# A change to a kernel

A Trainium2 kernel in raw Bass. Each change is traced through the code before it is run; then its result is given, and at the end why.

## The inputs

The reference program's inputs, by name, type and shape:

~~~text
x: float32 [64, 64, 512]
itok_B_0_7: int32 [64]
itok_B_0_6: int32 [64]
L0_cond_weights: float32 [8, 64, 64]
L0_ffn_w_gate_up: float32 [4096, 512]
L0_ffn_w_proj: float32 [512, 2048]
L1_cond_W: float32 [512, 512]
L1_cond_A: float32 [8, 16, 512]
L1_cond_Bm: float32 [8, 512, 16]
L1_cond_scalings: float32 [8]
L1_ffn_router_w: float32 [4096, 512]
L1_ffn_router_b: float32 [4096]
L1_ffn_expert_w: float32 [8, 512, 512]
L1_ffn_expert_b: float32 [8, 512]
~~~

## The kernel

This version passes the check below. Parts that the changes do not touch are left out, as marked.

~~~python
from contextlib import ExitStack
import concourse.bass as bass
from concourse import mybir
F32 = mybir.dt.float32
F32R = mybir.dt.float32r
BF16 = mybir.dt.bfloat16
I32 = mybir.dt.int32
U16 = mybir.dt.uint16
ALU = mybir.AluOpType
ACT = mybir.ActivationFunctionType
AX = mybir.AxisListType
P = 128
D = 512
DC = D // P
NB_SAMPLES = 64
C = 64
T = NB_SAMPLES * C
BLK = 512
SUB = BLK // P
NBLK = T // BLK
SPB = BLK // C
HID = 4 * D
HC = HID // P
GROUP = 64
E = 8
RANK = 16
NT = T // P
PT = 8
KT = 12
KD = 2
EPS = 1.1920928955078125e-07
SCALE_FLOOR = 1.0011717677116394e-08
UW = 2 * D
UNITS = [u for j in range(HC) for u in ([("up", j), ("down", j // 2)] if j % 2 == 0 else [("up", j)])]
NU = len(UNITS)
def units_of(j):
    return [k for k, u in enumerate(UNITS) if u == ("up", j) or (j % 2 == 0 and u == ("down", j // 2))]
FRONT_AT = {1: ("t0",), 2: ("t1",), 3: ("xa",), 5: ("h0",), 7: ("h1",)}
def names_in_order(first):
    mix = ["mix0", "mix1"]
    if first:
# ... lines 42 to 52 left out
FIRST = names_in_order(True)
REST = names_in_order(False)
TAIL = ["ss", "t0", "t1", "xa", "h0", "h1"]
# ... lines 56 to 67 left out
def build(nc, x, idx7, idx6, cond_w, w_ffn, WcT, AT, Bt, scal, rwT, rb, ewT, eb, out):
    h_dram = nc.dram_tensor("h_scratch", (NT, P, DC, 2, P), F32, kind="Internal").ap()
    lead_dram = nc.dram_tensor("lead_scratch", (NT, P, D), F32, kind="Internal").ap()
    code_dram = nc.dram_tensor("code_scratch", (NT, P, 2 * D), BF16, kind="Internal").ap()
    x1_dram = nc.dram_tensor("x1_scratch", (T, D), F32, kind="Internal").ap()
    root = ExitStack()
    with root:
        def sb(name, shape, dt, ctx=root):
            return ctx.enter_context(nc.sbuf_tensor(name, shape, dt))
        def pb(name, shape, ctx=root, dt=F32):
            return ctx.enter_context(nc.psum_tensor(name, shape, dt))
        def sem(name):
            return root.enter_context(nc.semaphore(name))
        ident = sb("ident", [P, P], F32)
# ... lines 82 to 136 left out
        p2 = ExitStack()
        HO = D // 2
        bias_sb = sb("bias_sb", [P, 2, E, HO], F32, p2)
        wts = sb("wts", [P, 2, 2, D], F32, p2)
        pow_id = sb("pow_id", [P, E, P], BF16, p2)
        one_col = sb("one_col", [P, 1], F32, p2)
        lead_in = sb("lead_in", [P, 2, D], F32, p2)
        code_in = sb("code_in", [P, 2, 2, D], BF16, p2)
        c_ring = sb("c_ring", [P, 4, E], F32, p2)
        p3 = ExitStack()
        eb_sb = sb("eb_sb", [P, E, D], F32, p3)
        acc = sb("acc", [P, 2, D], F32, p3)
# ... lines 149 to 151 left out
        L = sb("L", [P, 2, E, HO], F32, p2)
# ... lines 153 to 156 left out
        m2 = sb("m2", [P, HO], F32, p2)
        lead = sb("lead", [P, 2, D], F32, p2)
        sgn = sb("sgn", [P, 2, E * HO], BF16, p2)
        slot_code = sb("slot_code", [P, 2, 2, D], U16, p2)
        digits = sb("digits", [P, 2, HO], F32, p2)
        plane = [pb(f"plane{s}", [P, 2, HO], p2) for s in range(4)]
        spare = [pb(f"spare{s}", [P, 2, HO], p2) for s in range(2)]
        code = [pb(f"code{s}", [P, 2, HO], p2) for s in range(2)]
        p2.close()
        p3 = ExitStack()
        ex = [pb(f"ex{s}", [P, D], p3) for s in range(E)]
# ... lines 168 to 211 left out
        b_const = sem("b_const")
# ... lines 213 to 215 left out
        evac = sem("evac")
        tour = sem("tour")
        lead_ready = sem("lead_ready")
        spilled = sem("spilled")
        signs = sem("signs")
        code_done = sem("code_done")
        code_read = sem("code_read")
        dec = sem("dec")
        eraw_in = [sem(f"eraw_in{e}") for e in range(E)]
        ehi = sem("ehi")
        elo = sem("elo")
        eb_in = sem("eb_in")
# ... lines 228 to 230 left out
        spill_in = [sem("spill_in0"), sem("spill_in1")]
        summed = sem("summed")
# ... lines 233 to 237 left out
        A_USES = len(FIRST) + (NBLK - 1) * len(REST) + len(TAIL)
        def l1_use(l, name):
            return use(l + 1, name)
        def act_halves(i, k):
            if isinstance(i, int) and i == 0:
                return k
            return 2 + (i - 1) * 6 + k
        def l1_halves(l, k):
            if isinstance(l, int) and l == NBLK - 1:
                return 2 + (NBLK - 1) * 6 + k
            return act_halves(l + 1, 2 + k)
        XB = x.rearrange("(i s p) t -> i p s t", s=SUB, p=P)
        X1B = x1_dram.rearrange("(i s p) t -> i p s t", s=SUB, p=P)
        HB = h_dram.rearrange("(i s) p c v k -> i c v p s k", s=SUB)
        HT = h_dram.rearrange("n p c v k -> n p (c v k)")
        OT = out.rearrange("(n p) d -> n p d", p=P)
        X1T = x1_dram.rearrange("(n p) d -> n p d", p=P)
        RWT = rwT.rearrange("(c p) (e o) -> e p c o", p=P, o=D)
        EWT = ewT.rearrange("(c p) (e o) -> e p c o", p=P, o=D)
        def one(ap, i):
            if isinstance(i, int):
                return ap[i]
            names = " ".join("abcdef"[:len(ap.shape) - 1])
            return ap[bass.ds(i, 1)].rearrange(f"z {names} -> (z a) {names[2:]}"
                                               .replace("(z a)", "(z a)"))
        @block.sync
        def _(sp):
# ... lines 265 to 270 left out
            def load_h(n, u):
                sp.dma_start(hb[:, u, :, :, :].bitcast(F32).rearrange("p c v k -> p (c v k)"), one(HT, n)).then_inc(hb_in[u], 16)
            sp.dma_start(subject_i[:, :], idx7).then_inc(subject_in, 16)
            for k in range(NU):
# ... lines 275 to 277 left out
                if k == 2:
                    sp.dma_start(x_mix[:, :, :], one(XB, 0)).then_inc(xmix_in, 16)
                    sp.dma_start(hid[:, 0, :].rearrange("p (c n) -> p c n", c=DC),
                                 AT.rearrange("(c p) n -> p c n", p=P)).then_inc(raw_small, 16)
# ... lines 282 to 288 left out
            sp.wait_ge(w_lo_ready, 3)
            sp.dma_start(x_res[:, :, :], one(XB, 0)).then_inc(xres_in, 16)
            with sp.Fori(1, NBLK) as i:
                mixed = sp.snap(use(i - 1, "mix1")[0] + 1)
                sp.wait_ge(drained, mixed)
                sp.dma_start(x_mix[:, :, :], one(XB, i)).then_inc(xmix_in, 16)
                gather_mix(i)
            sp.wait_ge(drained, use(NBLK - 1, f"gu{HC - 1}")[0] + 1)
# ... lines 297 to 303 left out
                    load_h(1, 1)
                if e == 5:
                    sp.wait_ge(h_stored, (NBLK - 1) * 128 + 64)
            def spill(n, u):
                sp.dma_start(one(lead_dram, n), lead[:, u, :]).then_inc(spilled, 16)
                sp.dma_start(one(code_dram, n), slot_code[:, u, :, :].bitcast(BF16).rearrange("p a n -> p (a n)")).then_inc(spilled, 16)
            def load_choices(n, u):
                sp.dma_start(lead_in[:, u, :], one(lead_dram, n)).then_inc(spill_in[u], 16)
                sp.dma_start(code_in[:, u, :, :].rearrange("p a n -> p (a n)"), one(code_dram, n)).then_inc(spill_in[u], 16)
            for u in range(2):
                sp.wait_ge(plane_filled, (u + 1) * PT)
                load_h(2 + u, u)
                sp.wait_ge(code_read, (u + 1) * 2)
                spill(u, u)
            sp.wait_ge(spilled, 64)
            load_choices(0, 0)
            load_choices(1, 1)
            with sp.Fori(1, NT // 2 - 1) as m:
                left = [sp.snap(m * (2 * PT) + (u + 1) * PT) for u in range(2)]
                chosen = [sp.snap(m * 4 + (u + 1) * 2) for u in range(2)]
                for u in range(2):
                    sp.wait_ge(plane_filled, left[u])
                    load_h(m * 2 + (2 + u), u)
                    sp.wait_ge(code_read, chosen[u])
                    spill(m * 2 + u, u)
            sp.wait_ge(plane_filled, (NT - 1) * PT)
            load_h(0, 0)
            for b in range(4):
                sp.wait_ge(plane_filled, (NT - 1) * PT + 4 + (b + 1))
                for e in (2 * b, 2 * b + 1):
                    sp.dma_start(eraw[:, e, :, :], EWT[e]).then_inc(eraw_in[e], 16)
                if b == 2:
                    sp.wait_ge(code_read, 2 * (NT - 1))
                    spill(NT - 2, 0)
            load_h(1, 1)
            sp.wait_ge(code_read, 2 * NT)
            sp.dma_start(xin[:, 0, :], X1T[0]).then_inc(x1_in[0], 16)
            sp.dma_start(eb_sb[:, :, :], eb).then_inc(eb_in, 16)
            sp.dma_start(xin[:, 1, :], X1T[1]).then_inc(x1_in[1], 16)
            load_choices(2, 0)
            spill(NT - 1, 1)
            def ahead(n, u, wait):
                if isinstance(n, int) and n == 0:
                    sp.wait_ge(bias_step, 1)
                else:
                    sp.wait_ge(exp_step, wait)
                sp.dma_start(xin[:, u, :], one(X1T, n + 2)).then_inc(x1_in[u], 16)
            def ahead_choices(n, u, wait):
                sp.wait_ge(summed, wait)
                load_choices(n + 3, 1 - u)
            for u in range(2):
                ahead(u, u, u * E + 1)
                ahead_choices(u, u, (u + 2) * E)
            with sp.Fori(1, NT // 2 - 2) as m:
                waits = [[sp.snap(m * (2 * E) + (u * E + k)) for k in (1, 2 * E)] for u in range(2)]
                for u in range(2):
                    ahead(m * 2 + u, u, waits[u][0])
                    ahead_choices(m * 2 + u, u, waits[u][1])
            sp.wait_ge(spilled, 32 * NT)
            for n in range(NT - 4, NT - 2):
                ahead(n, n % 2, n * E + 1)
                if n + 3 < NT:
                    ahead_choices(n, n % 2, (n + 2) * E)
            for u in range(2):
                sp.wait_ge(out_done[u], 16 * (NT // 2))
        @block.gpsimd
        def _(pool):
            nc.gpsimd.iota(adapter_i[:, :], pattern=[[0, 1]], base=0, channel_multiplier=1).then_inc(consts, 1)
            nc.gpsimd.memset(ident[:, :], 0.0).then_inc(ident_ready, 1)
            pool.wait_ge(ident_ready, 1)
            nc.gpsimd.affine_select(out=ident[:, :], in_=ident[:, :], compare_op=ALU.not_equal, fill=1.0,
# ... lines 375 to 377 left out
            def power(i):
                pool.wait_ge(drained, use(i + 1, "ss")[0] + 1)
                if not (isinstance(i, int) and i == 0):
                    pool.wait_ge(x1_ready, i * SUB)
                nc.gpsimd.tensor_tensor(inv[:, :], var[:, :], minus_half[:, :], ALU.pow).then_inc(inv_ready, 1)
# ... lines 383 to 387 left out
        def _(act):
# ... lines 389 to 435 left out
            def adapt(l):
                act.wait_ge(xa_masked, l + 1)
                nc.scalar.activation(xa_hi[:, :], xa[:, :], ACT.Copy).then_inc(xa_hi_ready, 1)
# ... lines 439 to 444 left out
            def send_h(l, u):
                n, s = l1_use(l, f"h{u}")
                act.wait_ge(drained, n + 1)
                for b in range(2):
                    for v in range(2):
                        dst = HB[l, 2 * u + b, v] if isinstance(l, int) else \
                            HB[bass.ds(l, 1), 2 * u + b, v].rearrange("z p s k -> (z p) s k")
                        act.dma_start(dst, ht[:, b, v, :].bitcast(F32).rearrange("p (s k) -> p s k", k=P))\
                            .then_inc(h_stored, 16)
            def store_h(l, u):
                copy_h(l, u)
                send_h(l, u)
            def store_x1(i):
                act.wait_ge(x1_ready, (i + 1) * SUB)
                act.dma_start(one(X1B, i), x_res[:, :, :]).then_inc(x1_stored, 16)
# ... lines 460 to 491 left out
            def split_router(e):
                act.wait_ge(rraw_in[e], 16)
                nc.scalar.activation(rw_hi[:, e, :, :], rraw[:, e, :, :], ACT.Copy).then_inc(rhi, 1)
# ... lines 495 to 507 left out
            send_h(NBLK - 1, 1)
            for e in range(5, E):
                split_router(e)
            act.wait_ge(b_const, 1)
            act.wait_ge(braw_in, 16)
            def seed(s, b):
                nc.scalar.activation(plane[b][:, :, :], bias_sb[:, s, 2 * b:2 * b + 2, :], ACT.Copy).then_inc(seeded, 1)
            def evacuate(n, s, planes=range(4)):
                for b in planes:
                    act.wait_ge(plane_filled, n * PT + (4 * s + b + 1))
                    nc.scalar.activation(L[:, s, 2 * b:2 * b + 2, :], plane[b][:, :, :], ACT.Copy).then_inc(evac, 1)
                    if not (isinstance(n, int) and n == NT - 1 and s == 1):
                        act.wait_ge(evac, n * PT + (4 * s + b + 1))
                        seed(1 - s, b)
            def stand(n, s):
                act.wait_ge(tour, n * (2 * KT) + (s + 1) * KT)
                if not isinstance(n, int) or n * 2 + s > 1:
                    act.wait_ge(code_done, n * 2 + (s - 1))
                flat = L[:, s, :, :].rearrange("p e n -> p (e n)")
                nc.scalar.activation(sgn[:, s, :], flat, ACT.Sign).then_inc(signs, 1)
                act.wait_ge(signs, n * 4 + (2 * s + 1))
                nc.scalar.activation(sgn[:, s, :], sgn[:, s, :], ACT.Relu, scale=255.0, bias=one_col[:, :]).then_inc(signs, 1)
            def router(n, u):
                evacuate(n, 0)
                if not (isinstance(n, int) and n == 0):
                    stand(n - 1, 1)
                evacuate(n, 1)
                stand(n, 0)
            def weigh(n, u, trip):
                act.wait_ge(spill_in[u], trip * 32 + 32)
                if not (isinstance(n, int) and n < 2):
                    act.wait_ge(summed, n * E - E)
                nc.scalar.activation(wts[:, u, 0, :], lead_in[:, u, :], ACT.Sigmoid).then_inc(w_ready, 1)
                nc.scalar.activation(wts[:, u, 1, :], lead_in[:, u, :], ACT.Sigmoid, scale=-1.0).then_inc(w_ready, 1)
            act.wait_ge(drained, A_USES - 1)
            seed(0, 0)
# ... lines 544 to 548 left out
            router(0, 0)
            router(1, 1)
            router(2, 0)
            with act.Fori(1, NT // 2 - 3) as m:
                router(m * 2 + 1, 1)
                router(m * 2 + 2, 0)
            weigh(0, 0, 0)
            weigh(1, 1, 0)
            for n in range(NT - 5, NT - 1):
                router(n, n % 2)
            def split_expert(e):
                act.wait_ge(eraw_in[e], 16)
                nc.scalar.activation(ew_hi[:, e, :, :], eraw[:, e, :, :], ACT.Copy).then_inc(ehi, 1)
# ... lines 562 to 575 left out
            def store(n, u):
                act.wait_ge(exp_step, n * E + E)
                act.dma_start(one(OT, n), res[:, u, :]).then_inc(out_done[u], 16)
            def load_h(n, u):
                act.dma_start(hb[:, u, :, :, :].bitcast(F32).rearrange("p c v k -> p (c v k)"), one(HT, n)).then_inc(hb_in[u], 16)
            def seed_expert(n, e):
                act.wait_ge(exp_step, n * E + (e + 1))
                nc.scalar.activation(ex[e][:, :], eb_sb[:, e, :], ACT.Copy).then_inc(ex_seeded, 1)
# ... lines 584 to 596 left out
        def _(dve):
# ... lines 598 to 666 left out
            def hidden(i, j):
                product(i, j)
                low_and_squares(i, j)
# ... lines 670 to 686 left out
            def adapt(l):
                n, s = l1_use(l, "xa")
                dve.wait_ge(filled, n + 1)
                if isinstance(l, int):
                    m = lmask[:, l * SPB:(l + 1) * SPB]
                else:
                    m = lmask[:, bass.ds(l * SPB, SPB)]
                nc.vector.tensor_tensor(xa[:, :].rearrange("p (b c) -> p b c", c=C),
                                        slot[s % 2][:, 0, :].rearrange("p (b c) -> p b c", c=C),
                                        m.unsqueeze(2).to_broadcast([P, SPB, C]), ALU.mult).then_inc(xa_masked, 1)
                dve.wait_ge(xa_hi_ready, l + 1)
                nc.vector.tensor_tensor(xa_lo[:, :], xa[:, :], xa_hi[:, :].bitcast(F32), ALU.subtract).then_inc(drained, 1)
            def split_h(l, u):
                n, s = l1_use(l, f"h{u}")
                dve.wait_ge(act_half, l1_halves(l, 2 + u) + 1)
                nc.vector.tensor_tensor(ht[:, :, 1, :], slot[s % 2][:, :, :], ht[:, :, 0, :].bitcast(F32),
                                        ALU.subtract).then_inc(drained, 1)
# ... lines 704 to 728 left out
            def split_router(e):
                dve.wait_ge(rhi, e + 1)
                nc.vector.tensor_tensor(rw_lo[:, e, :, :], rraw[:, e, :, :], rw_hi[:, e, :, :].bitcast(F32),
                                        ALU.subtract).then_inc(rlo, 1)
            finish(NBLK - 1)
            turn(NBLK - 1, 0)
            turn(NBLK - 1, 1)
            split_router(0)
            split_router(1)
            adapt(NBLK - 1)
            split_router(2)
            nc.vector.memset(one_col[:, :], 1.0).then_inc(b_const, 1)
            for e in range(E):
                nc.vector.tensor_scalar(pow_id[:, e, :], ident[:, :], float(2 ** (E - e)), None, ALU.mult).then_inc(b_const, 1)
            split_h(NBLK - 1, 0)
            split_router(3)
            split_h(NBLK - 1, 1)
# ... lines 746 to 748 left out
            tt = nc.vector.tensor_tensor
            FIELD = 0x7F800000
            FOLD = 0x7B80
            def highest(chosen):
                nc.vector.tensor_scalar(digits[:, 0, :].bitcast(I32), chosen.bitcast(I32), FIELD, None,
                                        ALU.bitwise_and).then_inc(dec, 1)
            def others(chosen):
                tt(digits[:, 1, :], chosen, digits[:, 0, :], ALU.subtract).then_inc(dec, 1)
            def keep(u, s):
                upper = digits[:, :, :].bitcast(U16).rearrange("p a (n b) -> p a n b", b=2)[:, :, :, 1]
                nc.vector.tensor_scalar(slot_code[:, u, :, s * HO:(s + 1) * HO], upper, FOLD, None,
                                        ALU.bitwise_and).then_inc(code_read, 1)
            def half(n, s, u, decode=True):
                cnt = [0]
                def step(ins):
                    ins.then_inc(tour, 1)
                    cnt[0] += 1
                def after(k):
                    dve.wait_ge(tour, n * (2 * KT) + (s * KT + k))
                ps = 1 - s
                pu = u if s == 1 else 1 - u
                do = slice(ps * HO, (ps + 1) * HO)
                chosen = code[ps][:, 0, :]
                def before(k):
                    return n * (2 * KD) + ((s - 1) * KD + k)
                dve.wait_ge(evac, n * PT + 4 * (s + 1))
                step(tt(top4[:, :, :], L[:, s, 0:4, :], L[:, s, 4:8, :], ALU.max))
                step(tt(low4[:, :, :], L[:, s, 0:4, :], L[:, s, 4:8, :], ALU.min))
                after(1)
                step(tt(top2[:, :, :], top4[:, 0:2, :], top4[:, 2:4, :], ALU.max))
                after(2)
                step(tt(low4[:, 0:2, :], low4[:, 0:2, :], low4[:, 2:4, :], ALU.max))
                step(tt(top4[:, 0:2, :], top4[:, 0:2, :], top4[:, 2:4, :], ALU.min))
                after(3)
                step(tt(m1[:, :], top2[:, 0, :], top2[:, 1, :], ALU.max))
                after(5)
                step(tt(low4[:, 0:2, :], low4[:, 0:2, :], top4[:, 0:2, :], ALU.max))
                step(tt(m2[:, :], top2[:, 0, :], top2[:, 1, :], ALU.min))
                after(7)
                step(tt(low4[:, 0, :], low4[:, 0, :], low4[:, 1, :], ALU.max))
                if decode:
                    dve.wait_ge(code_done, n * 2 + s)
                    highest(chosen)
                after(9)
                step(tt(m2[:, :], m2[:, :], low4[:, 0, :], ALU.max))
                if decode:
                    dve.wait_ge(dec, before(1))
                    others(chosen)
                after(10)
                step(tt(L[:, s, 0:4, :], L[:, s, 0:4, :], m2[:, :].unsqueeze(1).to_broadcast([P, 4, HO]), ALU.subtract))
                step(tt(L[:, s, 4:8, :], L[:, s, 4:8, :], m2[:, :].unsqueeze(1).to_broadcast([P, 4, HO]), ALU.subtract))
                assert cnt[0] == KT
                if s == 0 and not (isinstance(n, int) and n < 2):
                    dve.wait_ge(spilled, n * 32 - 32)
                tt(lead[:, u, s * HO:(s + 1) * HO], m1[:, :], m2[:, :], ALU.subtract).then_inc(lead_ready, 1)
                if decode:
                    if s == 1 and not (isinstance(n, int) and n < 2):
                        dve.wait_ge(spilled, n * 32 - 32)
                    dve.wait_ge(dec, before(KD))
                    dve.wait_ge(lead_ready, n * 2 + (s + 1))
                    keep(pu, ps)
            def decode_last():
                k = (2 * NT - 1) * KD
                dve.wait_ge(code_done, 2 * NT)
                highest(code[1][:, 0, :])
                dve.wait_ge(dec, k + 1)
                others(code[1][:, 0, :])
                dve.wait_ge(dec, k + 2)
                keep(1, 1)
            def router(n, u):
                half(n, 0, u)
                half(n, 1, u)
            def total(n, e, k):
                if e == 0:
                    dve.wait_ge(w_ready, n * 2 + 2)
                if not (isinstance(n, int) and n == 0 and e == 0):
                    dve.wait_ge(summed, n * E + e)
                nc.vector.scalar_tensor_tensor(
                    lead_in[:, k % 2, :].bitcast(BF16).rearrange("p (a n) -> p a n", a=2), code_in[:, k % 2, :, :], float(2 ** (E - e)), wts[:, k % 2, :, :],
                    ALU.is_equal, ALU.mult, accum_out=c_ring[:, k, e:e + 1]).then_inc(summed, 1)
            half(0, 0, 0, decode=False)
            half(0, 1, 0)
            router(1, 1)
            router(2, 0)
            with dve.Fori(1, NT // 2 - 3) as m:
                router(m * 2 + 1, 1)
                router(m * 2 + 2, 0)
            sums = [(n, e) for n in range(2) for e in range(E)]
            for n in range(NT - 5, NT):
                for s in range(2 if n < NT - 1 else 1):
                    half(n, s, n % 2)
                    for t, e in sums[:2]:
                        total(t, e, t)
                    del sums[:2]
            def split_expert(e):
                dve.wait_ge(ehi, e + 1)
                nc.vector.tensor_tensor(ew_lo[:, e, :, :], eraw[:, e, :, :], ew_hi[:, e, :, :].bitcast(F32),
                                        ALU.subtract).then_inc(elo, 1)
            for e in range(3):
                split_expert(e)
            half(NT - 1, 1, 1)
            split_expert(3)
            split_expert(4)
            decode_last()
            for e in range(5, E):
                split_expert(e)
            def bias(n, e, k, trip):
                u = k % 2
                if e == 0:
                    dve.wait_ge(x1_in[u], trip * 16)
                    dve.wait_ge(summed, n * E + E)
                else:
                    dve.wait_ge(bias_step, n * E + e)
                nc.vector.scalar_tensor_tensor(acc[:, u, :], eb_sb[:, e, :], c_ring[:, k, e:e + 1],
                                               (xin if e == 0 else acc)[:, u, :], ALU.mult, ALU.add).then_inc(bias_step, 1)
            def expert(n, e, k, trip):
                u = k % 2
                base = acc
                if e != 0:
                    dve.wait_ge(exp_step, n * E + e)
                elif isinstance(n, int) and n == 0:
                    dve.wait_ge(bias_step, E)
                else:
                    dve.wait_ge(x1_in[u], (trip + 1) * 16)
                    dve.wait_ge(summed, n * E + E)
                    base = xin
                dve.wait_ge(ex_filled, n * E + (e + 1))
                if e == E - 1 and not (isinstance(n, int) and n < 2):
                    dve.wait_ge(out_done[u], trip * 16)
                nc.vector.scalar_tensor_tensor((res if e == E - 1 else acc)[:, u, :], ex[e][:, :], c_ring[:, k, e:e + 1],
                                               base[:, u, :], ALU.mult, ALU.add).then_inc(exp_step, 1)
            def tile(n, k, pair):
                for e in range(E):
                    expert(n, e, k, pair)
                    if not isinstance(n, int) or n + 2 < NT:
                        total(n + 2, e, (k + 2) % 4)
            dve.wait_ge(eb_in, 16)
            for e in range(E):
                bias(0, e, 0, 1)
# ... lines 888 to 895 left out
        def _(pe):
            mm = nc.tensor.matmul
            def take(n):
                if not (isinstance(n, int) and n < 2):
                    pe.wait_ge(drained, n - 1)
            def mix(i):
                pe.wait_ge(xmix_in, (i + 1) * 16)
                pe.wait_ge(mixw_in, (i + 1) * (16 * SPB))
                for u in range(2):
                    n, s = use(i, f"mix{u}")
                    take(n)
                    for b in range(2):
                        c = 2 * u + b
                        for k in range(SUB):
                            last = mm(slot[s % 2][:, b, k * P:(k + 1) * P], x_mix[:, k, c * P:(c + 1) * P], mixw[:, k, :],
                                      start=True, stop=True)
                    last.then_inc(filled, 1)
            def quant(k):
                n, s = use(0, f"q{k}")
                take(n)
                pe.wait_ge(q_in, 2 * k + 1)
                for b in range(2):
                    last = mm(slot[s % 2][:, b, :], group_mean[:, :], q_mag[:, k % 3, b * D:(b + 1) * D], start=True, stop=True)
                last.then_inc(filled, 1)
# ... lines 920 to 959 left out
            def adapt(l):
                n, s = l1_use(l, "xa")
                take(n)
                pe.wait_ge(drained, l1_use(l, "t1")[0] + 1)
                prods = [(w, y, c) for c in range(DC) for w, y in ((a_hi, x1t_hi), (a_hi, x1t_lo), (a_lo, x1t_hi))]
                for q, (w, y, c) in enumerate(prods):
                    last = mm(slot[s % 2][:, 0, :], w[:, c, :], y[:, c, :], start=(q == 0), stop=(q == len(prods) - 1))
                last.then_inc(filled, 1)
            def linear(l, u):
                n, s = l1_use(l, f"h{u}")
                take(n)
                for b in range(2):
                    o = slice((2 * u + b) * P, (2 * u + b + 1) * P)
                    q = 0
                    for c in range(DC):
                        for w, y in ((wc_hi, x1t_hi), (wc_hi, x1t_lo), (wc_lo, x1t_hi)):
                            mm(slot[s % 2][:, b, :], w[:, c, o], y[:, c, :], start=(q == 0), stop=False)
                            q += 1
                    if u == 0 and b == 0:
                        pe.wait_ge(drained, l1_use(l, "xa")[0] + 1)
                    mm(slot[s % 2][:, b, :], b_hi[:, o], xa_hi[:, :], start=False, stop=False)
                    mm(slot[s % 2][:, b, :], b_hi[:, o], xa_lo[:, :], start=False, stop=False)
                    last = mm(slot[s % 2][:, b, :], b_lo[:, o], xa_hi[:, :], start=False, stop=True)
                last.then_inc(filled, 1)
# ... lines 984 to 986 left out
            mix(0)
            pe.wait_ge(ident_ready, 2)
            for j in range(HC):
                gu(0, j)
# ... lines 991 to 1015 left out
            linear(NBLK - 1, 0)
            linear(NBLK - 1, 1)
            pe.wait_ge(drained, A_USES - 1)
            pe.wait_ge(b_const, 1 + E)
            def codes(n, s):
                pe.wait_ge(signs, n * 4 + (2 * s + 2))
                if not (isinstance(n, int) and n == 0):
                    pe.wait_ge(code_read, n * 2 + (s - 1))
                for e in range(E):
                    last = mm(code[s][:, 0, :], pow_id[:, e, :], sgn[:, s, e * HO:(e + 1) * HO],
                              start=(e == 0), stop=(e == E - 1))
                last.then_inc(code_done, 1)
            def router(n, u, trip, first=False):
                for s in range(2):
                    o = slice(s * HO, (s + 1) * HO)
                    for b in range(4):
                        if s == 0 and b == 0:
                            pe.wait_ge(hb_in[u], trip * 16 + 16)
                        if first and s == 0:
                            pe.wait_ge(rlo, 2 * b + 2)
                        pe.wait_ge(seeded, n * PT + (4 * s + b + 1))
                        w = slice(2 * b, 2 * b + 2)
                        for c in range(DC):
                            mm(plane[b][:, :, :], hb[:, u, c, 0, :], rw_hi[:, w, c, o], start=False, stop=False,
                               skip_group_check=True)
                            mm(plane[b][:, :, :], hb[:, u, c, 1, :], rw_hi[:, w, c, o], start=False, stop=False,
                               skip_group_check=True)
                            last = mm(plane[b][:, :, :], hb[:, u, c, 0, :], rw_lo[:, w, c, o], start=False, stop=True,
                                      skip_group_check=True)
                        last.then_inc(plane_filled, 1)
                        if b == 1 and not first:
                            codes(n - 1, s)
            router(0, 0, 0, first=True)
            router(1, 1, 0)
            router(2, 0, 1)
# ... lines 1051 to 1054 left out
            def experts(m, u, first=False):
                pe.wait_ge(hb_in[u], (m + NT // 2) * 16 + 16)
                for e in range(E):
                    if first:
                        if e < 4:
                            pe.wait_ge(evac, NT * PT - 3 + e)
                        if e == 2:
                            codes(NT - 1, 0)
                        if e == 5:
                            codes(NT - 1, 1)
                        pe.wait_ge(elo, e + 1)
                        if e == 6:
                            pe.wait_ge(code_read, 2 * NT)
                    else:
                        pe.wait_ge(ex_seeded, m * (2 * E) + (u * E - E + e + 1))
                    for c in range(DC):
                        mm(ex[e][:, :], hb[:, u, c, 0, :], ew_hi[:, e, c, :], start=(first and c == 0), stop=False,
# ... lines 1072 to 1074 left out
                        last = mm(ex[e][:, :], hb[:, u, c, 0, :], ew_lo[:, e, c, :], start=False, stop=(c == DC - 1),
                                  skip_group_check=True)
                    last.then_inc(ex_filled, 1)
            experts(0, 0, first=True)
            experts(0, 1)
# ... lines 1080 to 1082 left out
def kernel(**inputs):
# ... lines 1084 to 1106 left out
    for name, a in laid_out.items():
        a = np.ascontiguousarray(a)
        arrays[f"in_{name}"] = a
        args.append(nc.dram_tensor(f"in_{name}", a.shape, mybir.dt.from_np(a.dtype), kind="ExternalInput").ap())
    args.append(nc.dram_tensor("out_0", (T, D), F32, kind="ExternalOutput").ap())
# ... lines 1112 to 1115 left out
~~~

## The check

Each version is built for the chip and then run in the instruction-level simulator with its race detector on. The run must end, and the outputs must be finite and agree with the reference within bounds. A version can fail by a data race, a semaphore race, a deadlock, NaN or inf, wrong values, a read of memory that it has not written, or a refusal by the build. The simulator fills memory that was never written with NaN and refuses most reads of bytes that still belong to an earlier tile.

## Change 1, to the kernel above

~~~diff
--- before.py
+++ after.py
@@ -31,6 +31,7 @@
 EPS = 1.1920928955078125e-07
 SCALE_FLOOR = 1.0011717677116394e-08
 UW = 2 * D
+STEP = [128.0, 32.0, 8.0, 2.0]
 UNITS = [u for j in range(HC) for u in ([("up", j), ("down", j // 2)] if j % 2 == 0 else [("up", j)])]
 NU = len(UNITS)
 def units_of(j):
@@ -68,7 +69,7 @@
 def build(nc, x, idx7, idx6, cond_w, w_ffn, WcT, AT, Bt, scal, rwT, rb, ewT, eb, out):
     h_dram = nc.dram_tensor("h_scratch", (NT, P, DC, 2, P), F32, kind="Internal").ap()
     lead_dram = nc.dram_tensor("lead_scratch", (NT, P, D), F32, kind="Internal").ap()
-    code_dram = nc.dram_tensor("code_scratch", (NT, P, 2 * D), BF16, kind="Internal").ap()
+    code_dram = nc.dram_tensor("code_scratch", (NT, P, 4 * D), BF16, kind="Internal").ap()
     x1_dram = nc.dram_tensor("x1_scratch", (T, D), F32, kind="Internal").ap()
     root = ExitStack()
     with root:
@@ -138,10 +139,11 @@
         HO = D // 2
         bias_sb = sb("bias_sb", [P, 2, E, HO], F32, p2)
         wts = sb("wts", [P, 2, 2, D], F32, p2)
-        pow_id = sb("pow_id", [P, E, P], BF16, p2)
-        one_col = sb("one_col", [P, 1], F32, p2)
+        step_col = sb("step_col", [P, 4], F32, p2)
         lead_in = sb("lead_in", [P, 2, D], F32, p2)
         code_in = sb("code_in", [P, 2, 2, D], BF16, p2)
+        half_in = sb("half_in", [P, 2, 4, HO], U16, p2)
+        digits = sb("digits", [P, 2, D], F32, p2)
         c_ring = sb("c_ring", [P, 4, E], F32, p2)
         p3 = ExitStack()
         eb_sb = sb("eb_sb", [P, E, D], F32, p3)
@@ -157,11 +159,8 @@
         m2 = sb("m2", [P, HO], F32, p2)
         lead = sb("lead", [P, 2, D], F32, p2)
         sgn = sb("sgn", [P, 2, E * HO], BF16, p2)
-        slot_code = sb("slot_code", [P, 2, 2, D], U16, p2)
-        digits = sb("digits", [P, 2, HO], F32, p2)
+        half_code = sb("half_code", [P, 2, 4, HO], U16, p2)
         plane = [pb(f"plane{s}", [P, 2, HO], p2) for s in range(4)]
-        spare = [pb(f"spare{s}", [P, 2, HO], p2) for s in range(2)]
-        code = [pb(f"code{s}", [P, 2, HO], p2) for s in range(2)]
         p2.close()
         p3 = ExitStack()
         ex = [pb(f"ex{s}", [P, D], p3) for s in range(E)]
@@ -216,11 +215,14 @@
         evac = sem("evac")
         tour = sem("tour")
         lead_ready = sem("lead_ready")
-        spilled = sem("spilled")
+        lead_out = [sem("lead_out0"), sem("lead_out1")]
+        half_out = [sem("half_out0"), sem("half_out1")]
         signs = sem("signs")
-        code_done = sem("code_done")
-        code_read = sem("code_read")
+        placed = sem("placed")
+        joined = sem("joined")
+        half_in_done = sem("half_in_done")
         dec = sem("dec")
+        decoded = sem("decoded")
         eraw_in = [sem(f"eraw_in{e}") for e in range(E)]
         ehi = sem("ehi")
         elo = sem("elo")
@@ -304,66 +306,83 @@
                     load_h(1, 1)
                 if e == 5:
                     sp.wait_ge(h_stored, (NBLK - 1) * 128 + 64)
-            def spill(n, u):
-                sp.dma_start(one(lead_dram, n), lead[:, u, :]).then_inc(spilled, 16)
-                sp.dma_start(one(code_dram, n), slot_code[:, u, :, :].bitcast(BF16).rearrange("p a n -> p (a n)")).then_inc(spilled, 16)
-            def load_choices(n, u):
+            def spill_lead(n, u):
+                sp.dma_start(one(lead_dram, n), lead[:, u, :]).then_inc(lead_out[u], 16)
+            def spill_half(n, s):
+                sp.dma_start(one(code_dram, n)[:, s * (2 * D):(s + 1) * (2 * D)],
+                             half_code[:, s, :, :].bitcast(BF16).rearrange("p q n -> p (q n)")).then_inc(half_out[s], 16)
+            def load_lead(n, u):
                 sp.dma_start(lead_in[:, u, :], one(lead_dram, n)).then_inc(spill_in[u], 16)
-                sp.dma_start(code_in[:, u, :, :].rearrange("p a n -> p (a n)"), one(code_dram, n)).then_inc(spill_in[u], 16)
+            def load_halves(n):
+                sp.dma_start(half_in[:, :, :, :].bitcast(BF16).rearrange("p s q n -> p (s q n)"), one(code_dram, n)).then_inc(half_in_done, 16)
+            def spill(n, u, first, both, second):
+                sp.wait_ge(joined, first)
+                spill_half(n, 0)
+                sp.wait_ge(lead_ready, both)
+                spill_lead(n, u)
+                sp.wait_ge(joined, second)
+                spill_half(n, 1)
             for u in range(2):
                 sp.wait_ge(plane_filled, (u + 1) * PT)
                 load_h(2 + u, u)
-                sp.wait_ge(code_read, (u + 1) * 2)
-                spill(u, u)
-            sp.wait_ge(spilled, 64)
-            load_choices(0, 0)
-            load_choices(1, 1)
+                spill(u, u, 2 * u + 1, 2 * u + 2, 2 * u + 2)
+            for u in range(2):
+                sp.wait_ge(lead_out[u], 16)
+                load_lead(u, u)
+            for s in range(2):
+                sp.wait_ge(half_out[s], 32)
+            load_halves(0)
             with sp.Fori(1, NT // 2 - 1) as m:
                 left = [sp.snap(m * (2 * PT) + (u + 1) * PT) for u in range(2)]
-                chosen = [sp.snap(m * 4 + (u + 1) * 2) for u in range(2)]
+                marks = [[sp.snap(m * 4 + (2 * u + k)) for k in (1, 2, 2)] for u in range(2)]
                 for u in range(2):
                     sp.wait_ge(plane_filled, left[u])
                     load_h(m * 2 + (2 + u), u)
-                    sp.wait_ge(code_read, chosen[u])
-                    spill(m * 2 + u, u)
+                    spill(m * 2 + u, u, *marks[u])
             sp.wait_ge(plane_filled, (NT - 1) * PT)
             load_h(0, 0)
             for b in range(4):
                 sp.wait_ge(plane_filled, (NT - 1) * PT + 4 + (b + 1))
                 for e in (2 * b, 2 * b + 1):
                     sp.dma_start(eraw[:, e, :, :], EWT[e]).then_inc(eraw_in[e], 16)
-                if b == 2:
-                    sp.wait_ge(code_read, 2 * (NT - 1))
-                    spill(NT - 2, 0)
+                if b == 0:
+                    spill(NT - 2, 0, 2 * NT - 3, 2 * NT - 2, 2 * NT - 2)
             load_h(1, 1)
-            sp.wait_ge(code_read, 2 * NT)
+            sp.wait_ge(joined, 2 * NT)
             sp.dma_start(xin[:, 0, :], X1T[0]).then_inc(x1_in[0], 16)
             sp.dma_start(eb_sb[:, :, :], eb).then_inc(eb_in, 16)
             sp.dma_start(xin[:, 1, :], X1T[1]).then_inc(x1_in[1], 16)
-            load_choices(2, 0)
-            spill(NT - 1, 1)
+            load_lead(2, 0)
+            sp.wait_ge(decoded, 2)
+            load_halves(2)
+            spill(NT - 1, 1, 2 * NT - 1, 2 * NT, 2 * NT)
             def ahead(n, u, wait):
                 if isinstance(n, int) and n == 0:
                     sp.wait_ge(bias_step, 1)
                 else:
                     sp.wait_ge(exp_step, wait)
                 sp.dma_start(xin[:, u, :], one(X1T, n + 2)).then_inc(x1_in[u], 16)
-            def ahead_choices(n, u, wait):
+            def ahead_choices(n, u, wait, ready):
+                sp.wait_ge(decoded, ready)
+                load_halves(n + 3)
                 sp.wait_ge(summed, wait)
-                load_choices(n + 3, 1 - u)
+                load_lead(n + 3, 1 - u)
             for u in range(2):
                 ahead(u, u, u * E + 1)
-                ahead_choices(u, u, (u + 2) * E)
+                ahead_choices(u, u, (u + 2) * E, u + 3)
             with sp.Fori(1, NT // 2 - 2) as m:
                 waits = [[sp.snap(m * (2 * E) + (u * E + k)) for k in (1, 2 * E)] for u in range(2)]
+                ready = [sp.snap(m * 2 + (u + 3)) for u in range(2)]
                 for u in range(2):
                     ahead(m * 2 + u, u, waits[u][0])
-                    ahead_choices(m * 2 + u, u, waits[u][1])
-            sp.wait_ge(spilled, 32 * NT)
+                    ahead_choices(m * 2 + u, u, waits[u][1], ready[u])
+            for u in range(2):
+                sp.wait_ge(lead_out[u], 16 * (NT // 2))
+                sp.wait_ge(half_out[u], 16 * NT)
             for n in range(NT - 4, NT - 2):
                 ahead(n, n % 2, n * E + 1)
                 if n + 3 < NT:
-                    ahead_choices(n, n % 2, (n + 2) * E)
+                    ahead_choices(n, n % 2, (n + 2) * E, n + 3)
             for u in range(2):
                 sp.wait_ge(out_done[u], 16 * (NT // 2))
         @block.gpsimd
@@ -508,7 +527,7 @@
             send_h(NBLK - 1, 1)
             for e in range(5, E):
                 split_router(e)
-            act.wait_ge(b_const, 1)
+            act.wait_ge(b_const, 4)
             act.wait_ge(braw_in, 16)
             def seed(s, b):
                 nc.scalar.activation(plane[b][:, :, :], bias_sb[:, s, 2 * b:2 * b + 2, :], ACT.Copy).then_inc(seeded, 1)
@@ -522,11 +541,14 @@
             def stand(n, s):
                 act.wait_ge(tour, n * (2 * KT) + (s + 1) * KT)
                 if not isinstance(n, int) or n * 2 + s > 1:
-                    act.wait_ge(code_done, n * 2 + (s - 1))
+                    act.wait_ge(joined, n * 2 + (s - 1))
                 flat = L[:, s, :, :].rearrange("p e n -> p (e n)")
                 nc.scalar.activation(sgn[:, s, :], flat, ACT.Sign).then_inc(signs, 1)
-                act.wait_ge(signs, n * 4 + (2 * s + 1))
-                nc.scalar.activation(sgn[:, s, :], sgn[:, s, :], ACT.Relu, scale=255.0, bias=one_col[:, :]).then_inc(signs, 1)
+                act.wait_ge(signs, n * 2 + (s + 1))
+                for q in range(4):
+                    at = slice(2 * q * HO, (2 * q + 2) * HO)
+                    nc.scalar.activation(sgn[:, s, at].bitcast(U16), sgn[:, s, at], ACT.Relu,
+                                         scale=255.0 * STEP[q], bias=step_col[:, q:q + 1]).then_inc(placed, 1)
             def router(n, u):
                 evacuate(n, 0)
                 if not (isinstance(n, int) and n == 0):
@@ -534,7 +556,7 @@
                 evacuate(n, 1)
                 stand(n, 0)
             def weigh(n, u, trip):
-                act.wait_ge(spill_in[u], trip * 32 + 32)
+                act.wait_ge(spill_in[u], trip * 16 + 16)
                 if not (isinstance(n, int) and n < 2):
                     act.wait_ge(summed, n * E - E)
                 nc.scalar.activation(wts[:, u, 0, :], lead_in[:, u, :], ACT.Sigmoid).then_inc(w_ready, 1)
@@ -549,12 +571,12 @@
             router(0, 0)
             router(1, 1)
             router(2, 0)
-            with act.Fori(1, NT // 2 - 3) as m:
+            with act.Fori(1, NT // 2 - 5) as m:
                 router(m * 2 + 1, 1)
                 router(m * 2 + 2, 0)
             weigh(0, 0, 0)
             weigh(1, 1, 0)
-            for n in range(NT - 5, NT - 1):
+            for n in range(NT - 9, NT - 1):
                 router(n, n % 2)
             def split_expert(e):
                 act.wait_ge(eraw_in[e], 16)
@@ -737,9 +759,8 @@
             split_router(1)
             adapt(NBLK - 1)
             split_router(2)
-            nc.vector.memset(one_col[:, :], 1.0).then_inc(b_const, 1)
-            for e in range(E):
-                nc.vector.tensor_scalar(pow_id[:, e, :], ident[:, :], float(2 ** (E - e)), None, ALU.mult).then_inc(b_const, 1)
+            for q in range(4):
+                nc.vector.memset(step_col[:, q:q + 1], STEP[q]).then_inc(b_const, 1)
             split_h(NBLK - 1, 0)
             split_router(3)
             split_h(NBLK - 1, 1)
@@ -749,28 +770,37 @@
             tt = nc.vector.tensor_tensor
             FIELD = 0x7F800000
             FOLD = 0x7B80
-            def highest(chosen):
-                nc.vector.tensor_scalar(digits[:, 0, :].bitcast(I32), chosen.bitcast(I32), FIELD, None,
+            def join(n, s):
+                dve.wait_ge(placed, n * 8 + 4 * (s + 1))
+                if not (isinstance(n, int) and n == 0):
+                    dve.wait_ge(half_out[s], n * 16)
+                bits = sgn[:, s, :].bitcast(U16).rearrange("p (e n) -> p e n", e=E)
+                tt(half_code[:, s, :, :], bits[:, 0:4, :], bits[:, 4:8, :], ALU.bitwise_or).then_inc(joined, 1)
+            def decode(n, k):
+                u = k % 2
+                dve.wait_ge(half_in_done, n * 16 + 16)
+                tt(half_in[:, :, 0:2, :], half_in[:, :, 0:2, :], half_in[:, :, 2:4, :], ALU.bitwise_or).then_inc(dec, 1)
+                dve.wait_ge(dec, n * 4 + 1)
+                nc.vector.scalar_tensor_tensor(digits[:, 1, :].rearrange("p (s n) -> p s n", s=2), half_in[:, :, 0, :], 2.0,
+                                               half_in[:, :, 1, :], ALU.mult, ALU.add).then_inc(dec, 1)
+                dve.wait_ge(dec, n * 4 + 2)
+                nc.vector.tensor_scalar(digits[:, 0, :].bitcast(I32), digits[:, 1, :].bitcast(I32), FIELD, None,
                                         ALU.bitwise_and).then_inc(dec, 1)
-            def others(chosen):
-                tt(digits[:, 1, :], chosen, digits[:, 0, :], ALU.subtract).then_inc(dec, 1)
-            def keep(u, s):
+                dve.wait_ge(dec, n * 4 + 3)
+                tt(digits[:, 1, :], digits[:, 1, :], digits[:, 0, :], ALU.subtract).then_inc(dec, 1)
+                dve.wait_ge(dec, n * 4 + 4)
+                if not (isinstance(n, int) and n < 2):
+                    dve.wait_ge(summed, n * E - E)
                 upper = digits[:, :, :].bitcast(U16).rearrange("p a (n b) -> p a n b", b=2)[:, :, :, 1]
-                nc.vector.tensor_scalar(slot_code[:, u, :, s * HO:(s + 1) * HO], upper, FOLD, None,
-                                        ALU.bitwise_and).then_inc(code_read, 1)
-            def half(n, s, u, decode=True):
+                nc.vector.tensor_scalar(code_in[:, u, :, :].bitcast(U16), upper, FOLD, None,
+                                        ALU.bitwise_and).then_inc(decoded, 1)
+            def half(n, s, u, trip, joins=True):
                 cnt = [0]
                 def step(ins):
                     ins.then_inc(tour, 1)
                     cnt[0] += 1
                 def after(k):
                     dve.wait_ge(tour, n * (2 * KT) + (s * KT + k))
-                ps = 1 - s
-                pu = u if s == 1 else 1 - u
-                do = slice(ps * HO, (ps + 1) * HO)
-                chosen = code[ps][:, 0, :]
-                def before(k):
-                    return n * (2 * KD) + ((s - 1) * KD + k)
                 dve.wait_ge(evac, n * PT + 4 * (s + 1))
                 step(tt(top4[:, :, :], L[:, s, 0:4, :], L[:, s, 4:8, :], ALU.max))
                 step(tt(low4[:, :, :], L[:, s, 0:4, :], L[:, s, 4:8, :], ALU.min))
@@ -786,70 +816,58 @@
                 step(tt(m2[:, :], top2[:, 0, :], top2[:, 1, :], ALU.min))
                 after(7)
                 step(tt(low4[:, 0, :], low4[:, 0, :], low4[:, 1, :], ALU.max))
-                if decode:
-                    dve.wait_ge(code_done, n * 2 + s)
-                    highest(chosen)
                 after(9)
                 step(tt(m2[:, :], m2[:, :], low4[:, 0, :], ALU.max))
-                if decode:
-                    dve.wait_ge(dec, before(1))
-                    others(chosen)
+                if joins:
+                    join(n if s else n - 1, 1 - s)
                 after(10)
                 step(tt(L[:, s, 0:4, :], L[:, s, 0:4, :], m2[:, :].unsqueeze(1).to_broadcast([P, 4, HO]), ALU.subtract))
                 step(tt(L[:, s, 4:8, :], L[:, s, 4:8, :], m2[:, :].unsqueeze(1).to_broadcast([P, 4, HO]), ALU.subtract))
                 assert cnt[0] == KT
                 if s == 0 and not (isinstance(n, int) and n < 2):
-                    dve.wait_ge(spilled, n * 32 - 32)
+                    dve.wait_ge(lead_out[u], trip * 16)
                 tt(lead[:, u, s * HO:(s + 1) * HO], m1[:, :], m2[:, :], ALU.subtract).then_inc(lead_ready, 1)
-                if decode:
-                    if s == 1 and not (isinstance(n, int) and n < 2):
-                        dve.wait_ge(spilled, n * 32 - 32)
-                    dve.wait_ge(dec, before(KD))
-                    dve.wait_ge(lead_ready, n * 2 + (s + 1))
-                    keep(pu, ps)
-            def decode_last():
-                k = (2 * NT - 1) * KD
-                dve.wait_ge(code_done, 2 * NT)
-                highest(code[1][:, 0, :])
-                dve.wait_ge(dec, k + 1)
-                others(code[1][:, 0, :])
-                dve.wait_ge(dec, k + 2)
-                keep(1, 1)
-            def router(n, u):
-                half(n, 0, u)
-                half(n, 1, u)
+            def router(n, u, trip):
+                half(n, 0, u, trip)
+                half(n, 1, u, trip)
             def total(n, e, k):
                 if e == 0:
                     dve.wait_ge(w_ready, n * 2 + 2)
+                    dve.wait_ge(decoded, n + 1)
                 if not (isinstance(n, int) and n == 0 and e == 0):
                     dve.wait_ge(summed, n * E + e)
                 nc.vector.scalar_tensor_tensor(
                     lead_in[:, k % 2, :].bitcast(BF16).rearrange("p (a n) -> p a n", a=2), code_in[:, k % 2, :, :], float(2 ** (E - e)), wts[:, k % 2, :, :],
                     ALU.is_equal, ALU.mult, accum_out=c_ring[:, k, e:e + 1]).then_inc(summed, 1)
-            half(0, 0, 0, decode=False)
-            half(0, 1, 0)
-            router(1, 1)
-            router(2, 0)
-            with dve.Fori(1, NT // 2 - 3) as m:
-                router(m * 2 + 1, 1)
-                router(m * 2 + 2, 0)
-            sums = [(n, e) for n in range(2) for e in range(E)]
-            for n in range(NT - 5, NT):
+            half(0, 0, 0, 0, joins=False)
+            half(0, 1, 0, 0)
+            router(1, 1, 0)
+            router(2, 0, 1)
+            with dve.Fori(1, NT // 2 - 5) as m:
+                router(m * 2 + 1, 1, m)
+                router(m * 2 + 2, 0, m + 1)
+            early = [(n, e) for n in range(2) for e in [None] + list(range(E))]
+            for n in range(NT - 9, NT):
                 for s in range(2 if n < NT - 1 else 1):
-                    half(n, s, n % 2)
-                    for t, e in sums[:2]:
-                        total(t, e, t)
-                    del sums[:2]
+                    half(n, s, n % 2, n // 2)
+                    if early:
+                        t, e = early.pop(0)
+                        if e is None:
+                            decode(t, t)
+                        else:
+                            total(t, e, t)
+            for t, e in early:
+                total(t, e, t)
             def split_expert(e):
                 dve.wait_ge(ehi, e + 1)
                 nc.vector.tensor_tensor(ew_lo[:, e, :, :], eraw[:, e, :, :], ew_hi[:, e, :, :].bitcast(F32),
                                         ALU.subtract).then_inc(elo, 1)
             for e in range(3):
                 split_expert(e)
-            half(NT - 1, 1, 1)
+            half(NT - 1, 1, 1, NT // 2 - 1)
             split_expert(3)
             split_expert(4)
-            decode_last()
+            join(NT - 1, 1)
             for e in range(5, E):
                 split_expert(e)
             def bias(n, e, k, trip):
@@ -881,6 +899,8 @@
                 for e in range(E):
                     expert(n, e, k, pair)
                     if not isinstance(n, int) or n + 2 < NT:
+                        if e == 0:
+                            decode(n + 2, (k + 2) % 4)
                         total(n + 2, e, (k + 2) % 4)
             dve.wait_ge(eb_in, 16)
             for e in range(E):
@@ -1016,15 +1036,6 @@
             linear(NBLK - 1, 0)
             linear(NBLK - 1, 1)
             pe.wait_ge(drained, A_USES - 1)
-            pe.wait_ge(b_const, 1 + E)
-            def codes(n, s):
-                pe.wait_ge(signs, n * 4 + (2 * s + 2))
-                if not (isinstance(n, int) and n == 0):
-                    pe.wait_ge(code_read, n * 2 + (s - 1))
-                for e in range(E):
-                    last = mm(code[s][:, 0, :], pow_id[:, e, :], sgn[:, s, e * HO:(e + 1) * HO],
-                              start=(e == 0), stop=(e == E - 1))
-                last.then_inc(code_done, 1)
             def router(n, u, trip, first=False):
                 for s in range(2):
                     o = slice(s * HO, (s + 1) * HO)
@@ -1043,8 +1054,6 @@
                             last = mm(plane[b][:, :, :], hb[:, u, c, 0, :], rw_lo[:, w, c, o], start=False, stop=True,
                                       skip_group_check=True)
                         last.then_inc(plane_filled, 1)
-                        if b == 1 and not first:
-                            codes(n - 1, s)
             router(0, 0, 0, first=True)
             router(1, 1, 0)
             router(2, 0, 1)
@@ -1058,13 +1067,7 @@
                     if first:
                         if e < 4:
                             pe.wait_ge(evac, NT * PT - 3 + e)
-                        if e == 2:
-                            codes(NT - 1, 0)
-                        if e == 5:
-                            codes(NT - 1, 1)
                         pe.wait_ge(elo, e + 1)
-                        if e == 6:
-                            pe.wait_ge(code_read, 2 * NT)
                     else:
                         pe.wait_ge(ex_seeded, m * (2 * E) + (u * E - E + e + 1))
                     for c in range(DC):
~~~

### Trace

Step 1. Hunks in order.
- STEP: four constants 128, 32, 8, 2.
- `code_dram` grows to 4*D columns.
- SBUF: `pow_id` and `one_col` go. `step_col` and `half_in` arrive, `digits` doubles and moves ahead of p3, and `half_code` replaces `slot_code`.
- PSUM: `spare` and `code` go.
- Semaphores: `spilled`, `code_done` and `code_read` go. `lead_out[2]`, `half_out[2]`, `placed`, `joined`, `half_in_done` and `decoded` arrive.
- SP: `spill` and `load_choices` are split into lead and halves, and the load sequence is rewritten.
- ACT: `b_const` wait 4, `stand` writes U16 in four pieces, `weigh` counts 16 per trip, loop end is NT//2-5.
- DVE: `step_col` memsets, `join`, `decode`, a new `half` signature, the `early` list, and `decode` in `tile`.
- PE: `codes` and its waits go.

Step 2. Does the new code number equal the old one? Sign gives 1, 0 or -1. Relu of 255*STEP*x + STEP gives 256*STEP, STEP or 0. The largest is 32640+128 = 32768, which fits U16. Piece q covers experts 2q and 2q+1, so experts 0..7 carry 128,128,32,32,8,8,2,2. `join` ORs e with e+4. `decode` ORs rows 0:2 with 2:4, so row 0 holds experts 0,2,4,6 and row 1 holds 1,3,5,7. Then 2*row0 + row1 gives 256,128,64,32,16,8,4,2, which is `float(2 ** (E - e))`. The top choice is 256 times larger, so its exponents are 136..143. FOLD 0x7B80 clears exponent bit 3 and leaves 128..135. The values agree.

Step 3. Are the operands legal? The OR operands are U16 in and out. Raw bits pass unchanged in the bitwise mode, as the Trainium skill's page on DVE scalar operands and raw-bit mode states. The multiply-add reads U16 from SBUF and writes F32 of shape [P,2,HO], and the sums stay exact. The in-place Relu keeps two bytes per element. Nothing refused here.

Step 4. Space. Against `pow_id` 2048 B and the old `digits` 2048 B stand `half_in` 4096 B, the new `digits` 4096 B and 12 B more in `step_col`: net about 4108 B. Much of the allocation is in lines left out, so the total cannot be formed. PSUM shrinks.

Step 5. `b_const`: four memsets give 4, ACT waits 4, and each piece reads one column of `step_col`. The PE wait of 1+E is gone together with `codes`. Written before read.

Step 6. Can `join` and `stand` collide on `sgn`? `stand(n, s)` increments `signs` once and waits `n * 2 + (s + 1)`: 1 for (0,0), 2 for (0,1), 64 for (31,1). `placed` rises 4 per stand, and `join` waits `n * 8 + 4 * (s + 1)`. Reuse of `sgn[:, s]` waits joined `n * 2 + (s - 1)`. For (1,0) that is 1, which is join(0,0); for (3,1) it is 6, which is join(2,1). Ordered both ways.

Step 7. Does overwriting `half_code` or `lead` outrun its spill? join(n,s) waits `half_out[s]` at n*16, the n earlier spills of that half. At most one spill per semaphore is in flight, so no mixed completion can satisfy the wait. This respects the one-semaphore-per-in-flight-slot rule in the Trainium skill's DMA page. For lead, n=3 uses trip 1 and waits lead_out[1]>=16, tile 1's spill; n=4 waits lead_out[0]>=32, tiles 0 and 2. Those counts agree with the slots.

Step 8. Does SP's order stall the main stream? Tile 0: load_h(2,0), then joined>=1, lead_ready>=2, joined>=2. The last comes from join(0,1) inside half(1,0), for which tile 1 is already loaded. Tile 1 needs joined>=4 from half(2,0), and load_h(2,0) has been issued. A middle tile n needs join(n,1) in half(n+1,0), whose h was requested one tile earlier. The stream runs.

Step 9. Now the loads of `half_in`. `decode(n, k)` begins `dve.wait_ge(half_in_done, n * 16 + 16)`: decode(0) needs 16, decode(1) needs 32, decode(2) needs 48. The only increment is in `load_halves`, 16 per call. The SP calls, in order:
- `load_halves(0)` after the first two tiles' spills;
- none inside the Fori over m = 1..14;
- `load_halves(2)` after `sp.wait_ge(decoded, 2)`;
- `load_halves(n + 3)` in `ahead_choices`, starting at 3.
Is there a `load_halves(1)`? The whole SP text from the definition through the `out_done` waits is printed in this hunk, and no call with 1 stands in it. The name is local to SP, so an unseen ACT or gpsimd line cannot call it.

Step 10. Follow DVE. `early` is (0,None),(0,0)..(0,7),(1,None),(1,0)..(1,7): 18 entries, popped one per half from n = 23. Half (23,0) pops decode(0,0), whose wait of 16 is met by load_halves(0). Halves (23,1) through (27,0) pop the eight totals of tile 0. Those need w_ready>=2 from weigh(0), placed before router(23) on ACT with spill_in[0]>=16, and decoded>=1. All are met. Half (27,1) pops entry 9, decode(1,1), which waits half_in_done>=32 while the value is 16.

Step 11. Can SP raise it? SP is in its Fori around tile 27. spill(27) needs joined>=56, which is join(27,1), issued in half(28,0) after the blocked decode. Even past that, the next call sits behind joined>=64 and decoded>=2, and decoded=2 is decode(1)'s own increment. SP waits on DVE and DVE waits on SP for ever. ACT and PE then drain and stop at waits on tour, joined and seeded.

Step 12. Does something else fail before tile 27? load_halves(0) follows half_out[s]>=32 for both halves, so its DRAM bytes have landed. `digits` and `half_in` have no other writer at that time. decode(0) is chained by `dec` 1..4, and total(0,0) waits decoded>=1. The total's junk output goes to lead_in[0], ordered after the sigmoids by w_ready. On the SP side, xin and eb_sb loads come only after the hang. No race found ahead of it.

Step 13. Weighing. The arithmetic, the join chain and the spill counts hold. The space total is open but the growth is modest. One fault is certain on every schedule: half_in_done stays at 16 while decode(1,1) needs 32, and the only further load waits for that decode. The forecast is a hang near tile 27 in the simulator.

Verdict before the run: it deadlocks (chance of passing: 3 in 100).

### Result

The version deadlocked.

~~~text
DeadlockException: Deadlock detected!
simulate(): machine quiescent with 41 timeline(s) still parked — deadlock:
  core 0 I-1914: parked on SemWait { wait: SyncWait { sync_type: semaphore, id: 151, ant_name: Some("tour"), wait_mode: sem_ge_imm, wait_value: Some(684), wait_reg: None }, receive_overhead_ns: 4 }
  core 0 I-3629: parked on SemWait { wait: SyncWait { sync_type: semaphore, id: 160, ant_name: Some("half_in_done"), wait_mode: sem_ge_imm, wait_value: Some(32), wait_reg: None }, receive_overhead_ns: 7 }
  core 0 I-6402: parked on SemWait { wait: SyncWait { sync_type: semaphore, id: 146, ant_name: Some("seeded"), wait_mode: sem_ge_reg, wait_value: None, wait_reg: Some("PE_tmp_6399") }, receive_overhead_ns: 29 }
[cut]
~~~

## Trying a fix

Steps 9 to 11 found this fault. I-3629, parked on `half_in_done` at 32, is `decode(1, 1)`; no `load_halves(1)` exists. I-1914 at `tour` 684 = 28*24 + 12 is `stand(28, 0)`, downstream, as is I-6402 on `seeded`. The message is cut. Tile 1's load must follow `decoded` 1 and precede `spill(27)`.

~~~diff
--- before.py
+++ after.py
@@ -333,5 +333,5 @@
                 sp.wait_ge(half_out[s], 32)
             load_halves(0)
-            with sp.Fori(1, NT // 2 - 1) as m:
+            with sp.Fori(1, NT // 2 - 4) as m:
                 left = [sp.snap(m * (2 * PT) + (u + 1) * PT) for u in range(2)]
                 marks = [[sp.snap(m * 4 + (2 * u + k)) for k in (1, 2, 2)] for u in range(2)]
@@ -340,4 +340,10 @@
                     load_h(m * 2 + (2 + u), u)
                     spill(m * 2 + u, u, *marks[u])
+            sp.wait_ge(decoded, 1)
+            load_halves(1)
+            for n in range(NT - 8, NT - 2):
+                sp.wait_ge(plane_filled, (n + 1) * PT)
+                load_h(n + 2, n % 2)
+                spill(n, n % 2, 2 * n + 1, 2 * n + 2, 2 * n + 2)
             sp.wait_ge(plane_filled, (NT - 1) * PT)
             load_h(0, 0)
@@ -350,4 +356,5 @@
             load_h(1, 1)
             sp.wait_ge(joined, 2 * NT)
+            sp.wait_ge(lead_ready, 2 * NT)
             sp.dma_start(xin[:, 0, :], X1T[0]).then_inc(x1_in[0], 16)
             sp.dma_start(eb_sb[:, :, :], eb).then_inc(eb_in, 16)
~~~

After `spill(23)` the count `decoded` is already 1, so tile 1 loads before `decode(1, 1)` and raises `half_in_done` to 32. Tiles 24 to 29 keep their counts, written out. The added `lead_ready` wait names once more an order that `joined` at 64 already gives: the last read of `m1` and `m2` before loads into `xin`. The expert phase, never reached so far, may hide a race or wrong values, so the chance stays below certainty. Chance of passing: 76 in 100.

The patched version passed the check.

The run confirms that tile 1's load, placed between `spill(23)` and tile 24, cures the deadlock; the patched version was not run on a chip.

## Why change 1 failed

The deciding rule comes from the code: a wait needs enough increments that do not depend on it. Before the change, `load_choices(0, 0)` and `load_choices(1, 1)` both ran up front into separate slots. The single `half_in` lets tile 1 load only after decode 0 has read it. The same semaphore waits would hang a chip (not run).

The trace in hindsight. The forecast was right. Step 9 decided it by listing every `load_halves` call, and steps 10 and 11 followed it to `decode(1,1)` and the cycle. The last sentence of step 11 is wrong in one detail: ACT stops at `tour` and PE at `seeded`, while the wait on `joined`, for 56, is SP's in `spill(27)`. The cycle does not rest on that. The patched version settles for the checker the space total left open in step 4, as it keeps the same buffers. No decisive step used left-out lines.

To carry over. When a load is split into separate loads, or its buffer loses a slot, list the tile index of every load call beside every consumer's wait value. Check that each early consumer has its load issued before any wait that depends on that consumer.
